# A change to a kernel

A Trainium2 kernel in raw Bass. Each change is traced through the code before it is run; then its result is given, and at the end why.

## The inputs

From the reference program:

~~~python
kernel_name = 'mk_pixart_seq_d2_seqx_r4_8d52cf'
~~~

The reference program's inputs, by name, type and shape:

~~~text
x: float32 [2, 1024, 256]
ctx_1024: float32 [2, 154, 256]
cond_1024: float32 [2, 256]
L0_xcond_Wq: float32 [256, 256]
L0_xcond_bq: float32 [256]
L0_xcond_Wkv: float32 [256, 512]
L0_xcond_bkv: float32 [512]
L0_xcond_Wp: float32 [256, 256]
L0_xcond_bp: float32 [256]
L0_xcond_Wss_q: float32 [256, 512]
L0_xcond_bss_q: float32 [512]
L0_xcond_Wss_kv: float32 [256, 512]
L0_xcond_bss_kv: float32 [512]
L1_xcond_ln_gamma: float32 [256]
L1_xcond_ln_beta: float32 [256]
L1_xcond_Wq: float32 [256, 256]
L1_xcond_Wk: float32 [256, 256]
L1_xcond_Wv: float32 [256, 256]
L1_xcond_router_W: float32 [768, 3]
L1_xcond_router_b: float32 [3]
L1_xcond_e_w1: float32 [3, 768, 512]
L1_xcond_e_b1: float32 [3, 512]
L1_xcond_e_w2: float32 [3, 512, 256]
L1_xcond_e_b2: float32 [3, 256]
L1_xcond_gate_w1: float32 [768, 256]
L1_xcond_gate_b1: float32 [256]
L1_xcond_gate_w2: float32 [256, 256]
L1_xcond_gate_b2: float32 [256]
L1_xcond_out_w: float32 [256, 256]
L1_xcond_out_b: float32 [256]
~~~

## The kernel

This version passes the check below. Parts that the changes do not touch are left out, as marked.

~~~python
from contextlib import ExitStack
import numpy as np
import concourse.bass as bass
from concourse import mybir
F32 = mybir.dt.float32
F32R = mybir.dt.float32r
I32 = mybir.dt.int32
ALU = mybir.AluOpType
ACT = mybir.ActivationFunctionType
AXX = mybir.AxisListType.X
P = 128
B, LQ, D = 2, 1024, 256
LK = 154
NH, DH = 16, 16
KC = D // P
CT = 512
NC = B * LQ // CT
CPB = NC // B
TJ = CT // P
GH = 4
NG = NH // GH
NU = NG + 1
GR = NC * NG
KP = 160
KT = LK - P
E, RH = 3, 512
HB = E * RH // P
GB = D // P
M1 = HB + GB
W1N = M1 * P
SC1 = LK + E
EPS = 1e-5
TAIL3 = 96
PAIR = ((slice(0, 64), slice(64, 128)), (slice(64, 128), slice(0, 64)))
# ... lines 35 to 41 stand in the diff
    _at += _w
SMW = _at
SHAPES = {
# ... lines 45 to 52 left out
def build(nc, dram, out):
    ctx = ExitStack()
    with ctx:
        def sem(name):
            return ctx.enter_context(nc.semaphore(name))
        def sb(name, shape, dt=F32, where=ctx):
            return where.enter_context(nc.sbuf_tensor(name, list(shape), dt))
        pair = ctx.enter_context(nc.psum_tensor("pair", [P, 2, 512], F32))
        bank = [ctx.enter_context(nc.psum_tensor(f"bank{i}", [P, 512], F32)) for i in range(6)]
# ... lines 62 to 74 stand in the diff
        ctxt = sb("ctx_sb", (P, 3, D), F32, pre0)
# ... lines 76 to 81 stand in the diff
        raw.close()
        w2l = sb("w2l", (P, HB, D), F32R)
        b2 = sb("b2", (P, E, D))
        ab1 = sb("ab1", (P, M1, B))
        kq = sb("kq", (P, KC, B, SC1))
        vf = sb("vf", (P, KC, B, KP))
        vt = sb("vt", (P, KC, B, 32))
        mr = sb("mr", (P, B, E, LK))
        cr = sb("cr", (P, B, E))
# ... lines 91 to 95 left out
        def sm(name, i=0, n=1):
            return small[:, SM[name][0] + i:SM[name][0] + i + n]
        ops = ExitStack()
        ctxT = sb("ctxT_sb", (P, KC, B, KP), F32, ops)
        pw = sb("pw", (P, 3, KC, D), F32, ops)
        pk = sb("pk", (P, KC, B, KP), F32, ops)
        outb = sb("outb_sb", (P, D), F32, ops)
# ... lines 103 to 111 left out
        sb("place", (P, KC, W1N))
        l0 = ExitStack()
        KRW, KKW = GH * LK, GH * P
        keys_ = sb("keys", (P, B, NG, KRW + KKW + 2 * P), F32R, l0)
        kr, kk = keys_[:, :, :, 0:KRW], keys_[:, :, :, KRW:KRW + KKW]
        kt = keys_[:, :, :, KRW + KKW:KRW + KKW + 2 * P].rearrange("p b g (s n) -> p b g s n", s=2)
        bp = sb("bp_sb", (P, D), F32, l0)
        wp = sb("wp_sb", (P, KC, D), F32, l0)
        wqh = sb("wqh", (P, KC, NG, P), F32R, l0)
        wql = sb("wql", (P, KC, NG, P), F32R, l0)
        ssc = sb("ssc", (P, 8, B), F32, l0)
        vmain = sb("vmain", (P, B, NH, 32), F32, l0)
        vtail = sb("vtail", (P, B, NG, P), F32, l0)
# ... lines 125 to 128 left out
        nm = sb("nm", (P, 2, TJ, P), F32R, l0)
        rz = sb("rz", (P, NH), F32, l0)
        warm = sb("warm", (P, 1), F32, l0)
        csilu = sb("csilu", (P, KC, B), F32, l0)
# ... lines 133 to 150 stand in the diff
        mh, ml, mt = m_[:, :, 0, :], m_[:, :, 1, :], m_[0:TAIL3, :, 2, :]
        gw2 = sb("gw2_sb", (P, KC, D), F32, l1)
# ... lines 153 to 176 left out
        hs = sb("hs", (P, 3, 2, CT), F32R, l1)
        l1.close()
# ... lines 179 to 194 stand in the diff
        pj_d, qh_r, ql_r = sem("proj_done"), sem("qh_ready"), sem("ql_ready")
        s1_d, mx_d, nm_d = sem("rowscores_done"), sem("max_done"), sem("shift_added")
        st_d, ex_d, av_d, u_r = sem("keyscores_done"), sem("exp_done"), sem("av_done"), sem("u_ready")
        uz_d, z_r, zt_d, zt_r = sem("uz_done"), sem("z_ready"), sem("zt_done"), sem("zt_ready")
        wp_d, xb_r, x1_r = sem("wp_done"), sem("xb_ready"), sem("x1_ready")
        m_mm, mt_r, m_h, m_l = sem("m_mm"), sem("tail_keys_copied"), sem("m_hi"), sem("m_lo")
        l_r, l_t, nf_r, nh_r, nl_r = sem("l_ready"), sem("l_taken"), sem("nxf_ready"), sem("nxh_ready"), sem("nxl_ready")
        sc_d, nm1_r, e1_d, pn_r, w_t = sem("sc_done"), sem("nmx_ready"), sem("e1_done"), sem("pn_ready"), sem("w_taken")
        wh_r, w_r, lg_r, le_r, pr_r = sem("wh_ready"), sem("w_ready"), sem("lg_ready"), sem("le_ready"), sem("pr_ready")
        h_mm, h_r, g_mm, gz_r, th_r = sem("h_mm"), sem("h_ready"), sem("g_mm"), sem("gz_ready"), sem("th_ready")
        w2_r, hh_r, hl_r = sem("w2_split"), sem("hidden_hi"), sem("hidden_lo")
        y_mm, y_r, f_r, o_r = sem("y_mm"), sem("y_used"), sem("delta_ready"), sem("out_ready")
# ... lines 207 to 228 stand in the diff
                fill = [()] * 6
                first = list(front1(0))
                if c > 0 and gi < 2:
                    fill = [(s,) for t in (0, 1) for s in tile_steps(TJ * (c - 1) + 2 * gi + t)]
# ... lines 233 to 248 left out
                for i in () if c and gi < 2 else (2, 5) if gi == 2 else (0, 2, 4, 5) if c == 0 or gi == 3 and prep < len(PREP) - 6 else (0, 2, 5):
                    if i == (5 if gi == 2 else 2) and c >= CPB:
                        fill[i] += (("m", 2 * (c - CPB) + gi - 2), ("m_taken", 2 * (c - CPB) + gi - 2))
# ... lines 252 to 257 stand in the diff
                order += [fill[5]]
                for step in order:
# ... lines 260 to 307 left out
        def l1_steps():
# ... lines 309 to 334 left out
            yield from products(NC - 1, HB - 2)
            yield from products(NC - 1, HB - 1)
# ... lines 337 to 342 stand in the diff
            return [B_F[0][:, :], B_F[1][:, :]] if c else B_S
# ... lines 344 to 346 left out
        def walk(steps, parts):
            for s in steps:
                if s[0] in parts:
                    parts[s[0]](*s[1:])
        block = ctx.enter_context(nc.Block())
        @block.sync
        def _(sp):
# ... lines 354 to 366 stand in the diff
                if n == 1:
                    sp.wait_ge(prep_r, len(OPS))
# ... lines 369 to 385 left out
        def _(pool):
            count = [0]
            def link(ins):
                count[0] += 1
# ... lines 390 to 414 stand in the diff
                for j in (2 * half, 2 * half + 1):
                    n = TJ * c + j
                    pool.wait_ge(ln_r, n + 1)
                    g_.tensor_tensor(x[:, n, :], x[:, n, :], bp[:], ALU.add).then_inc(xb_r, 1)
# ... lines 419 to 432 left out
            def piece(i):
                o = slice(256 * i, 256 * i + 256)
                pool.wait_ge(ld_b[i], 16)
                g_.tensor_copy(w1h[:, :, o], stage[1][:]).then_inc(w1_r, 1)
                pool.wait_ge(w1_r, 2 * i + 1)
                g_.tensor_tensor(w1l[:, :, o], stage[1][:], w1h[:, :, o], ALU.subtract).then_inc(w1_r, 1)
                if i + 1 < NW1:
# ... lines 440 to 447 stand in the diff
            pool.wait_ge(m_h, m_hi(MTAIL))
# ... lines 449 to 454 left out
            def final(n):
                pool.wait_ge(f_r, n + 1)
                g_.tensor_tensor(x[:, n, :], x[:, n, :], acc[:, n % TJ, :], ALU.add).then_inc(o_r, 1)
            walk(l1_steps(), {"hsplit": hsplit, "final": final, "ln_stats": lambda c: newton(NC + c)})
        @block.scalar
        def _(act):
            def load(dst, name):
# ... lines 462 to 486 stand in the diff
                if c:
                    act.wait_ge(xl_r, 2 * (c - 1) + half + 1)
                o = 2 * P * half
# ... lines 490 to 515 stand in the diff
                act.wait_ge(pj_d, g + 1)
                if g == 0:
                    act.wait_ge(xq_0, 2)
                if g >= 2:
                    act.wait_ge(st_d, (GH + 1) * (g - 1))
                for s_, (r, low) in enumerate(PAIR):
                    A(xq[r, g % 2, s_, :], B_P[g % 2][r, :], ACT.Identity,
                      bias=small[r, SM["bq"][0] + g % NG:SM["bq"][0] + g % NG + 1]).then_inc(qh_r, 1)
            def keys(g, k):
                n = (GH + 1) * g + k
                act.wait_ge(st_d, n + 1)
# ... lines 527 to 540 stand in the diff
            def ztr(n):
# ... lines 542 to 544 left out
                A(zt[:, n % 2, :, :], tok_bank(n, 1)[:, 0:D].rearrange("p (k n) -> p k n", k=KC), ACT.Copy).then_inc(zt_r, 1)
            def mpiece(n):
# ... lines 547 to 549 left out
                src = M_BANK[n]
# ... lines 551 to 581 left out
            def hidden(c, m):
                n = M1 * c + HORD.index(m)
                act.wait_ge(h_mm, n + 1)
                if m >= HB:
                    if c:
                        act.wait_ge(g_mm, TJ * c)
                    dst = hg[:, m - HB, :]
                else:
# ... lines 590 to 592 left out
                    dst = hid[:, q % 2, :]
                A(dst, B_H[n % 2][:, :], ACT.Silu, bias=ab1[:, m, c // CPB:c // CPB + 1]).then_inc(h_r, 1)
            def gate(n):
                act.wait_ge(gz_r, n + 1)
                if n >= TJ:
# ... lines 598 to 604 stand in the diff
        def _(dve):
            V = nc.vector
            count = [0]
            def link(ins):
                count[0] += 1
                ins.then_inc(dch, 1)
                dve.wait_ge(dch, count[0])
            def stats(tiles):
# ... lines 613 to 643 left out
            def xsplit(c, half):
                o = slice(2 * P * half, 2 * P * half + 2 * P)
                dve.wait_ge(xf_r, KC * (2 * c + half + 1))
                if c:
                    dve.wait_ge(pj_d, NG * c)
# ... lines 649 to 654 stand in the diff
            rsqrt(TJ, 3)
# ... lines 656 to 658 left out
            def adaln(half):
                dve.wait_ge(ss_mm, 2 - half)
                for i in (4 * half, 4 * half + 2):
                    ins = V.scalar_tensor_tensor(ssc[:, i:i + 2, :], SS_BANK[half][:, B * i:B * (i + 2)].rearrange("p (m b) -> p m b", b=B),
                                                 1.0 if i % 4 == 0 else 0.0, sm("bss", i, 2).unsqueeze(2).broadcast_to([P, 2, B]),
# ... lines 664 to 728 stand in the diff
                stats([(j, x[:, TJ * c + j, :]) for j in (2 * half, 2 * half + 1)])
            def chunk_rsqrt(c):
                guess().then_inc(rg_r, 1)
            def rows(g, q):
# ... lines 733 to 747 left out
            def uz(n):
# ... lines 749 to 753 left out
                V.tensor_tensor(z[:, n % 2, :].rearrange("p (h d) -> p h d", h=NH), heads[:, :, 0:DH],
                                rz[:].unsqueeze(2).broadcast_to([P, NH, DH]), ALU.mult).then_inc(z_r, 1)
            def wproj(n):
                dve.wait_ge(wp_d, n + 1)
                dve.wait_ge(xb_r, n + 1)
# ... lines 759 to 766 stand in the diff
                elif t[0] == "anchor_t":
                    m0 = 4 * t[1]
                    w = min(4, M1 - m0)
                    ins = V.tensor_tensor(ab1[:, m0:m0 + w, :], src[:, 0:32 * w].rearrange("p (m c) -> p m c", m=w)[:, :, 0:B],
                                          sm("b1", m0, w).unsqueeze(2).broadcast_to([P, w, B]), ALU.add)
# ... lines 772 to 786 stand in the diff
                    w = 2 - t[1]
                    dve.wait_ge(ld["outb"], 16)
                    ins = V.tensor_tensor(b2[:, 2 * t[1]:2 * t[1] + w, :], src[:, 0:w * D].rearrange("p (e n) -> p e n", e=w),
                                          outb[:].unsqueeze(1).broadcast_to([P, w, D]), ALU.add)
                else:
                    ins = V.tensor_tensor(cr[:], src[:, 0:B * E].rearrange("p (b e) -> p b e", b=B),
                                          sm("rb", 0, E).unsqueeze(1).broadcast_to([P, B, E]), ALU.add)
                ins.then_inc(prep_r, 1)
# ... lines 795 to 903 left out
            def final(n):
                c, j = divmod(n, TJ)
                dve.wait_ge(y_r, TJ * (E * c + E - 1) + j + 1)
                dve.wait_ge(th_r, n + 1)
                V.scalar_tensor_tensor(acc[:, j, :], th[:, j, :], 1.0, acc[:, j, :], ALU.add, ALU.mult).then_inc(f_r, 1)
# ... lines 909 to 915 stand in the diff
        @block.tensor
        def _(pe):
            mm = nc.tensor.matmul
            def same(column):
                return column.broadcast_to([P, P])
            def passes(dst, terms, first=True, last=True, free=False):
                for i, (a, b_) in enumerate(terms):
                    ins = mm(dst, a, b_, start=first and i == 0, stop=last and i == len(terms) - 1,
                             skip_group_check=free)
                return ins
# ... lines 926 to 935 stand in the diff
                w = P if t < 2 else 64
# ... lines 937 to 944 left out
            def xt(c, half):
                bank_ = ln_bank(c, half)
                if (c, half) != (0, 1):
                    take_tok(xf_r, KC * (2 * c + half + 1))
                for j in (2 * half, 2 * half + 1):
                    pe.wait_ge(ln_r, TJ * c + j + 1)
                    for k in range(KC):
                        ins = nc.tensor.transpose(bank_[:, 2 * P * k + P * (j % 2):2 * P * k + P * (j % 2) + P],
                                                  lnt[:, j, P * k:P * k + P], ident[:])
# ... lines 954 to 986 stand in the diff
                terms = [(wqh[:, k, gi, :], xh[:, k, :]), (wqh[:, k, gi, :], xl[:, k, :]), (wql[:, k, gi, :], xh[:, k, :])]
# ... lines 988 to 990 left out
            def rows(g, q):
# ... lines 992 to 999 stand in the diff
                    pe.wait_ge(mx_d, n)
# ... lines 1001 to 1004 left out
            def shift(g):
# ... lines 1006 to 1011 left out
            def keys(g, k):
# ... lines 1013 to 1038 stand in the diff
                for j in range(GH):
                    pe.wait_ge(ex_d, (GH + 1) * g + j + 1)
# ... lines 1041 to 1072 left out
            def prep(n):
# ... lines 1074 to 1088 left out
                elif t[0] == "w2":
                    pe.wait_ge(ld_a[4 + t[1]], 16)
                    pe.wait_ge(ld["outw"], 16)
# ... lines 1092 to 1097 stand in the diff
                    pe.wait_ge(ld["pwk" if t[0] == "pk" else "pwv"], 16)
                    ins = passes(bk_[:, 0:B * KP], [(w[:, k, P * t[1]:P * t[1] + P], ctxT[:, k].rearrange("p b n -> p (b n)"))
# ... lines 1100 to 1190 left out
            def part(c, m):
# ... lines 1192 to 1196 left out
                for j in range(TJ):
                    if r == 0 and q and j % 2 == 0:
                        pe.wait_ge(y_r, TJ * (E * c + e - 1) + j + 2)
                    hi, lo = hs[:, q % 3, 0, P * j:P * j + P], hs[:, q % 3, 1, P * j:P * j + P]
                    ins = passes(y_tile(j), [(hi, w2h[:, m, :]), (lo, w2h[:, m, :]), (hi, w2l[:, m, :])],
                                 first=r == 0 and j % 2 == 0, last=r == 3, free=True)
# ... lines 1203 to 1209 stand in the diff
def laid_out(v):
# ... lines 1211 to 1213 left out
    x, ctx_, cond = f("x"), f("ctx_1024"), f("cond_1024")
    zeros = lambda *s: np.zeros(s, x.dtype)
# ... lines 1216 to 1223 left out
    bk, low, one = cols(twice(bkv[None, :D])[0]), (p % 32 >= DH)[:, None], (p % 32 == DH)[:, None]
    a["small"] = np.concatenate([np.asarray(v, dtype=np.float32) for v in (
# ... lines 1226 to 1243 stand in the diff
    a["ctxT"] = cT
    a["wss"] = chunks(np.concatenate([f("L0_xcond_Wss_q"), f("L0_xcond_Wss_kv")], axis=1)).reshape(P, KC, 8, P)
# ... lines 1246 to 1260 left out
    dram = {n: nc.dram_tensor(f"in_{n}", s, F32, kind="ExternalInput").ap() for n, s in SHAPES.items()}
# ... lines 1262 to 1265 left out
~~~

## The check

Each version is built for the chip and then run in the instruction-level simulator with its race detector on. The run must end, and the outputs must be finite and agree with the reference within bounds. A version can fail by a data race, a semaphore race, a deadlock, NaN or inf, wrong values, a read of memory that it has not written, or a refusal by the build. The simulator fills memory that was never written with NaN and refuses most reads of bytes that still belong to an earlier tile.

## Change 1, to the kernel above

~~~diff
--- before.py
+++ after.py
@@ -35,7 +35,7 @@
 SM = {}
 _at = 0
 for _n, _w in (("cond", KC * B), ("bss", 8), ("bq", NG), ("bk", NG), ("gamma", KC), ("beta", KC),
-               ("b1", M1), ("rb", E), ("bkl", NG), ("bkh", NG), ("m0", 1), ("m1", 1), ("m26", 1),
+               ("b1", M1), ("rb", E), ("bkl", NG), ("bkh", NG), ("m0", 1), ("m1", 1), ("mvt", GH),
                ("mrow", GH), ("mkey", 2), ("mtail", 2 * GH), ("rwn", KC * E),
                ("rwa", KC * E), ("rwe", KC * E), ("eb2", KC * E), ("cond4", KC * 32)):
     SM[_n] = (_at, _at + _w)
@@ -62,13 +62,16 @@
         B_S, B_P, B_ST, B_U, B_TOK = [pair[:, i, :] for i in range(2)], bank[0:2], bank[2:4], bank[4], bank[5]
         B_Y, B_G, B_SC, B_H, B_F = B_S, bank[0], bank[1], bank[2:4], bank[4:6]
         SS_BANK = [B_U, B_P[1]]
-        K_BANK = [B_ST[0], B_ST[1], B_P[0], B_P[1]]
-        V_BANK = [B_U, B_TOK, B_ST[0], B_ST[1]]
+        V_BANK = [B_U, B_TOK]
         M_BANK = [B_TOK] * 4 + [(B_H[0], B_H[1], B_G)[n % 3] for n in range(8)]
         x = sb("x_sb", (P, NC * TJ, D))
         small = sb("small_sb", (P, SMW))
         ident = sb("ident_sb", (P, P))
         negI = sb("negI", (P, P), F32R)
+        early = ExitStack()
+        zeros = sb("zeros", (P, 512), F32R, early)
+        kc1 = sb("kc1", (P, NG, 2, KP), F32R, early)
+        early.close()
         w1h = sb("w1h", (P, KC, W1N), F32R)
         w1l = sb("w1l", (P, KC, W1N), F32R)
         pre0 = ExitStack()
@@ -76,6 +79,7 @@
         vtf = sb("vtf", (P, D), F32, pre0)
         bv = sb("bv_sb", (P, D), F32, pre0)
         xkv = sb("xkv", (P, KC, B, KP), F32, pre0)
+        wk = sb("wk_sb", (P, KC, NG, P), F32, pre0)
         pre0.close()
         raw = ExitStack()
         w2 = sb("w2", (P, HB, D), F32, raw)
@@ -133,18 +137,20 @@
         outw = sb("outw_sb", (P, KC, D), F32, l0)
         pre = ExitStack()
         wss = sb("wss_sb", (P, KC, 8, P), F32, pre)
-        wk = sb("wk_sb", (P, KC, NG, P), F32, pre)
+        xkv4 = sb("xkv4", (P, KC, B, GH, 32), F32, pre)
+        kc0 = sb("kc0", (P, NG, 2, KP), F32R, pre)
+        wq = sb("wq_sb", (P, KC, NG, P), F32, pre)
+        pre.close()
+        pt = sb("pt", (P, GH + 1, CT), F32, l0)
+        u = sb("u", (P, NU, CT), F32, l0)
+        xq = sb("xq", (P, 2, 2, CT), F32R, l0)
+        pre = ExitStack()
         wv = sb("wv_sb", (P, KC, D), F32, pre)
-        wq = sb("wq_sb", (P, KC, NG, P), F32, pre)
-        xkv4 = sb("xkv4", (P, KC, B, GH, 32), F32, pre)
-        klo = sb("klo", (P, 2, B, LK), F32R, pre)
-        kc = sb("kc", (P, NG, 2, B, KP), F32R, pre)
+        klo = sb("klo", (P, 2, LK), F32R, pre)
         pre.close()
-        xq = sb("xq", (P, 2, 2, CT), F32R, l0)
         z = sb("z", (P, 2, D), F32, l0)
         zt = sb("zt", (P, 2, KC, P), F32, l0)
-        pt = sb("pt", (P, GH + 1, CT), F32, l0)
-        u = sb("u", (P, NU, CT), F32, l0)
+        kc = (kc0, kc1)
         l0.close()
         l1 = ExitStack()
         m_ = sb("m_ev", (P, B, 3, W1N), F32R, l1)
@@ -179,16 +185,17 @@
         ld = {n: sem(f"ld_{n}") for n in SHAPES if n not in ("x", "wss", "w1n", "w1a", "ew2T")}
         ld_ss = [sem("ld_wss_q"), sem("ld_wss_kv")]
         ld_x = [sem(f"ld_x{c}") for c in range(NC)]
-        NW1 = W1N // 256
+        NW1, PIECE0 = W1N // 256, 2
         PE_PIECES = [("w1a", i) for i in range(4)] + [("ew2T", i) for i in range(3)]
         ld_a, ld_b = [sem(f"ld_piece{i}") for i in range(7)], [sem(f"ld_w1n{i}") for i in range(NW1)]
         stored = sem("stored")
-        kc_0, xq_0 = sem("key_pads_cleared"), sem("query_low_rows_cleared")
+        kc_0, xq_0, warm_r = sem("key_pads_cleared"), sem("query_low_rows_cleared"), sem("zeros_ready")
         silu_d, ss_mm, ss_r = sem("silu_done"), sem("ss_mm"), sem("ss_ready")
         zeroed, neg_r, wq_r = sem("zeroed"), sem("neg_ready"), sem("wq_split")
         cl_r, cl_t, xkv_r, x4_r, ones_r = sem("ctx_ln"), sem("ctx_t"), sem("xkv_ready"), sem("xkv4_ready"), sem("ones_ready")
         kg1_r = sem("lo_rows_hi")
         k_mm, kh_r, kg_r, v_mm, v_r = sem("k_mm"), sem("kh_ready"), sem("kg_ready"), sem("v_mm"), sem("v_ready")
+        vf_r = sem("value_features_ready")
         kr_r, kk_r, kt_r = sem("row_keys_ready"), sem("key_blocks_ready"), sem("key_tails_ready")
         prep_mm, prep_r, w1_r = sem("prep_mm"), sem("prep_ready"), sem("w1_split")
         ln_r, ln_t, xf_r, xh_r, xl_r = sem("ln_ready"), sem("ln_taken"), sem("xf_ready"), sem("xh_ready"), sem("xl_ready")
@@ -207,22 +214,19 @@
         rg_r, rs_r = sem("rsqrt_guess"), sem("rsqrt_ready")
         dch, pch = sem("vector_chain"), sem("pool_chain")
         ANCHOR = [[("anchor", i), ("anchor_t", i)] for i in range(4)]
-        OPS = [("pk", 0), ("v", 0), ("pk", 1), ("v", 1), ("kq", 0), ("b2", 0), ("kq", 1), ("b2", 1)]
+        OPS = [("pk", 0), ("v", 0), ("pk", 1), ("v", 1), ("kq", 0), ("kq", 1), ("b2", 0), ("b2", 1)]
         W2P = [[("w2", i, hf) for hf in range(2)] for i in range(3)]
-        PREP = OPS + [*ANCHOR[0], ("mr", 0), *ANCHOR[1], ("mr", 1), *ANCHOR[2], ("cr",), *ANCHOR[3],
+        PREP = OPS + [("k1", 0), ("k1", 1), *ANCHOR[0], ("mr", 0), *ANCHOR[1], ("mr", 1), *ANCHOR[2], ("cr",), *ANCHOR[3],
                       *W2P[0], *W2P[1], *W2P[2]]
         PI = {t: n for n, t in enumerate(PREP)}
         def tile_steps(n):
             return ("uz", n), ("zt", n), ("wp", n)
         def l0_steps():
-            yield from (("proj", 0, 0), ("proj", 0, 1))
-            for q in range(TJ):
-                yield ("rows", 0, q)
-                yield ("val", q)
-            yield ("shift", 0)
-            yield from (("proj", 1, 0), ("proj", 1, 1))
-            yield ("place", 1)
-            prep = 0
+            yield from (("kc", 0), ("kr", 0, 0), ("proj", 0, 0), ("proj", 0, 1), ("kc", 1), ("wq", 1))
+            yield from (("rows", 0, 0), ("val", 0), ("prep", 0), ("kk", 0, 0), ("rows", 0, 1), ("kc", 2), ("prep", 1))
+            yield from (("rows", 0, 2), ("kc", 3), ("prep", 2), ("rows", 0, 3), ("val", 1), ("kr", 0, 1), ("prep", 3))
+            yield from (("shift", 0), ("proj", 1, 0), ("proj", 1, 1), ("kk", 0, 1), ("prep", 4), ("prep", 5))
+            prep = 6
             for g in range(GR):
                 c, gi = divmod(g, NG)
                 n, m = g + 1, g + 2
@@ -252,6 +256,9 @@
                     elif prep < len(PREP):
                         fill[i] += (("prep", prep),)
                         prep += 1
+                if g in (2, 3):
+                    for i in range(3):
+                        fill[2 * i] += (("second", 3 * (g - 2) + i),)
                 more = n < GR
                 order = [("keys", g, 0), more and ("rows", n, 0), ("keys", g, 1), fill[0], ("keys", g, 2), more and ("rows", n, 1), ("keys", g, 3), fill[1], ("keys", g, 4), more and ("rows", n, 2), fill[2], m < GR and ("proj", m, 0), more and ("rows", n, 3), fill[3], ("av", g), fill[4], more and ("shift", n), m < GR and ("proj", m, 1)] if gi != 2 else [
                          ("keys", g, 0), more and ("rows", n, 0), ("keys", g, 1), fill[0], ("keys", g, 2), more and ("rows", n, 1), ("keys", g, 3), fill[1], ("keys", g, 4), more and ("rows", n, 2), fill[2], more and ("rows", n, 3), fill[3], ("av", g), fill[4], more and ("shift", n), m < GR and ("proj", m, 0), m < GR and ("proj", m, 1)]
@@ -337,6 +344,8 @@
         LAST = TJ * (NC - 1)
         def tok_bank(n, step):
             return B_TOK if n < LAST else (B_TOK, B_U)[(3 * (n - LAST) + step) % 2]
+        def key_psum(gi):
+            return B_ST[gi % 2][:, 0:LK]
         def ln_bank(c, half):
             return B_S[0] if (c, half) == (0, 1) else B_TOK
         def feat(c):
@@ -354,13 +363,21 @@
             def load(dst, name):
                 sp.dma_start(dst, dram[name]).then_inc(ld[name], 16)
             load(small[:], "small")
-            for half in (1, 0):
-                sp.dma_start(wss[:, :, 4 * half:4 * half + 4, :], dram["wss"][:, :, 4 * half:4 * half + 4, :]).then_inc(ld_ss[half], 16)
-                if half:
-                    load(wk[:], "wk")
+            sp.dma_start(wss[:, :, 4:8, :], dram["wss"][:, :, 4:8, :]).then_inc(ld_ss[1], 16)
+            load(ident[:], "ident")
+            load(wk[:], "wk")
+            sp.dma_start(wss[:, :, 0:4, :], dram["wss"][:, :, 0:4, :]).then_inc(ld_ss[0], 16)
+            load(wq[:], "wq")
             load(wv[:], "wv")
             load(bv[:], "bv")
+            load(ctxT[:], "ctxT")
+            load(pw[:, 1], "pwk")
+            load(pw[:, 2], "pwv")
+            load(pw[:, 0], "pwqT")
+            load(outw[:], "outw")
+            load(outb[:], "outb")
             load(wp[:], "wp")
+            load(bp[:], "bp")
             for c in range(1, NC):
                 sp.dma_start(x[:, TJ * c:TJ * c + TJ, :], dram["x"][:, TJ * c:TJ * c + TJ, :]).then_inc(ld_x[c], 16)
             for n, (name, i) in enumerate(PE_PIECES):
@@ -390,25 +407,27 @@
                 ins.then_inc(pch, 1)
                 pool.wait_ge(pch, count[0])
             g_ = nc.gpsimd
+            g_.memset(kc0[:, :, :, LK:KP].bitcast(F32), 0.0).then_inc(kc_0, 1)
+            g_.memset(kc1[:, :, :, LK:KP].bitcast(F32), 0.0).then_inc(kc_0, 1)
+            pool.wait_ge(kc_0, 2)
+            g_.memset(xq[64:P, :, 0, :].bitcast(F32), 0.0).then_inc(xq_0, 1)
+            pool.wait_ge(xq_0, 1)
+            g_.memset(xq[0:64, :, 1, :].bitcast(F32), 0.0).then_inc(xq_0, 1)
+            pool.wait_ge(xq_0, 2)
             g_.memset(nm[:].bitcast(F32), 0.0).then_inc(zeroed, 1)
-            g_.memset(kc[:, :, :, :, LK:KP].bitcast(F32), 0.0).then_inc(kc_0, 1)
             link(g_.memset(vmain[:], 0.0))
             g_.memset(vmain[:, :, :, DH:DH + 1], 1.0).then_inc(zeroed, 1)
             g_.memset(vtail[:], 0.0).then_inc(zeroed, 1)
             pool.wait_ge(zeroed, 3)
             pool.wait_ge(ld["small"], 16)
-            for j in range(GH):
-                r = slice(32 * j, 32 * j + 32)
-                link(g_.tensor_copy(vtail[r, :, :, 32 * j + DH:32 * j + DH + 1].rearrange("p b g o -> p (b g) o"),
-                                    small[r, SM["m26"][0]:SM["m26"][1]].unsqueeze(1).broadcast_to([32, B * NG, 1])))
-            pool.wait_ge(ss_mm, 2)
-            g_.memset(xq[GH * 16:P, :, 0, :].bitcast(F32), 0.0).then_inc(xq_0, 1)
-            pool.wait_ge(xq_0, 1)
-            g_.memset(xq[0:GH * 16, :, 1, :].bitcast(F32), 0.0).then_inc(xq_0, 1)
-            pool.wait_ge(xq_0, 2)
+            link(g_.tensor_copy(vtail[:].rearrange("p b g (j n) -> p (b g) j n", j=GH)[:, :, :, DH:DH + 1],
+                                sm("mvt", 0, GH).unsqueeze(1).unsqueeze(3).broadcast_to([P, B * NG, GH, 1])))
             g_.tensor_copy(kq[:, :, :, LK:SC1], sm("rwn", 0, KC * E).rearrange("p (k e) -> p k e", k=KC)
                            .unsqueeze(2).broadcast_to([P, KC, B, E])).then_inc(ones_r, 1)
             pool.wait_ge(ones_r, 1)
+            pool.wait_ge(xkv_r, KC * B)
+            g_.tensor_copy(xkv4[:].rearrange("p k b a n -> p (k b) a n"), xkv[:, :, :, P:KP].rearrange("p k b n -> p (k b) n")
+                           .unsqueeze(2).broadcast_to([P, KC * B, GH, 32])).then_inc(x4_r, 1)
             def xb(c, half):
                 if (c, half) == (0, 0):
                     pool.wait_ge(ld["bp"], 16)
@@ -440,8 +459,12 @@
                     pool.wait_ge(w1_r, 2 * i + 2)
                     pool.dma_start(stage[1][:], dram["w1n"][:, :, 256 * (i + 1):256 * (i + 2)]).then_inc(ld_b[i + 1], 16)
             def av(g):
-                if g < NW1:
-                    piece(g)
+                if g == PIECE0 + 2:
+                    pool.wait_ge(kr_r, 3 * GH)
+                    pool.wait_ge(kk_r, 3 * GH)
+                    pool.wait_ge(kt_r, 6)
+                if 0 <= g - PIECE0 < NW1:
+                    piece(g - PIECE0)
             pool.wait_ge(ln_t, 2)
             pool.dma_start(stage[1][:], dram["w1n"][:, :, 0:256]).then_inc(ld_b[0], 16)
             walk(l0_steps(), {"xt": xb, "keys": first_xb, "av": av, "rsqrt": newton, "ln_stats": lambda c: newton(NC + c)})
@@ -462,25 +485,16 @@
                 act.dma_start(dst, dram[name]).then_inc(ld[name], 16)
             load(ctxt[:], "ctx")
             act.dma_start(x[:, 0:TJ, :], dram["x"][:, 0:TJ, :]).then_inc(ld_x[0], 16)
-            load(ident[:], "ident")
-            load(wq[:], "wq")
             A = nc.scalar.activation
             act.wait_ge(ld["small"], 16)
             A(csilu[:], small[:, 0:KC * B].rearrange("p (k b) -> p k b", k=KC), ACT.Silu).then_inc(silu_d, 1)
-            load(bp[:], "bp")
-            load(ctxT[:], "ctxT")
-            load(pw[:, 0], "pwqT")
-            load(pw[:, 1], "pwk")
-            load(pw[:, 2], "pwv")
-            load(outw[:], "outw")
-            load(outb[:], "outb")
+            A(warm[:], sm("bq"), ACT.Exp)
             act.wait_ge(ss_r, 1)
             act.wait_ge(cl_t, 1)
-            for k in range(KC):
-                for b in range(B):
-                    for dst, o, w in ((0, P * b, P), (P, B * P + 32 * b, 32)):
-                        A(xkv[:, k, b, dst:dst + w], B_S[k][:, o:o + w], ACT.Identity, bias=ssc[:, 6 + k, b:b + 1],
-                          scale=ssc[:, 4 + k, b:b + 1]).then_inc(xkv_r, 1)
+            for b in range(B):
+                for k in range(KC):
+                    A(xkv[:, k, b, :], B_S[k][:, KP * b:KP * b + KP], ACT.Identity, bias=ssc[:, 6 + k, b:b + 1],
+                      scale=ssc[:, 4 + k, b:b + 1]).then_inc(xkv_r, 1)
             def xt(c, half):
                 b = c // CPB
                 act.wait_ge(ln_t, 2 * c + half + 1)
@@ -490,26 +504,51 @@
                 for k in range(KC):
                     A(xf[:, k, o:o + 2 * P], ln_bank(c, half)[:, 2 * P * k:2 * P * k + 2 * P], ACT.Identity, bias=ssc[:, 2 + k, b:b + 1],
                       scale=ssc[:, k, b:b + 1]).then_inc(xf_r, 1)
-            for gi in range(NG):
+            def key_parts(b, gi, src):
+                if b == 0 and gi >= 2:
+                    act.wait_ge(kg_r, gi - 1)
+                elif b:
+                    act.wait_ge(kg_r, NG + gi // 2 if gi >= 2 else NG - 1 + gi)
+                if b and gi == 3:
+                    act.wait_ge(prep_r, 1 + PI[("k1", 0)])
+                A(klo[:, gi % 2], src, ACT.Identity, bias=sm("bkl", gi), scale=sm("m1")).then_inc(kg1_r, 1)
+                for s_, (r, low) in enumerate(PAIR):
+                    A(kc[b][low, gi, s_, 0:LK], src[r], ACT.Identity, bias=small[r, SM["bkh"][0] + gi:SM["bkh"][0] + gi + 1],
+                      scale=small[r, SM["m0"][0]:SM["m0"][1]]).then_inc(kh_r, 1)
+            def kc_(gi):
                 act.wait_ge(k_mm, gi + 1)
-                k4 = K_BANK[gi][:, 0:B * KP].rearrange("p (b n) -> p b n", b=B)[:, :, 0:LK]
-                if gi >= 2:
-                    act.wait_ge(kg_r, gi - 1)
-                A(klo[:, gi % 2], k4, ACT.Identity, bias=sm("bkl", gi), scale=sm("m1")).then_inc(kg1_r, 1)
-                for s_, (r, low) in enumerate(PAIR):
-                    A(kc[low, gi, s_, :, 0:LK], k4[r], ACT.Identity, bias=small[r, SM["bkh"][0] + gi:SM["bkh"][0] + gi + 1],
-                      scale=small[r, SM["m0"][0]:SM["m0"][1]]).then_inc(kh_r, 1)
-                if gi == 1:
-                    act.wait_ge(ss_r, 2)
-                    xt(0, 0)
-                    xt(0, 1)
-            A(warm[:], sm("bq"), ACT.Exp)
-            def blocks(b):
-                act.wait_ge(kc_0, 1)
-                act.wait_ge(kg_r, NG)
+                key_parts(0, gi, key_psum(gi))
+            def blocks(b, part):
+                g0, g1 = ((0, 1), (1, NG))[part]
+                act.wait_ge(kc_0, 2)
+                act.wait_ge(kg_r, g1)
                 for j in range(GH):
-                    A(kk[:, b, :, P * j:P * j + P], kc[:, :, j // 2, b, 0:P], ACT.Copy, scale=sm("mkey", j % 2)).then_inc(kk_r, 1)
-            blocks(0)
+                    A(kk[:, 0, g0:g1, P * j:P * j + P], kc0[:, g0:g1, j // 2, 0:P], ACT.Copy, scale=sm("mkey", j % 2)).then_inc(kk_r, 1)
+            def second(j):
+                if j < GH:
+                    act.wait_ge(kg_r, NG + 2)
+                    act.wait_ge(prep_r, 1 + PI[("k1", 1)])
+                    A(kk[:, 1, :, P * j:P * j + P], kc1[:, :, j // 2, 0:P], ACT.Copy, scale=sm("mkey", j % 2)).then_inc(kk_r, 1)
+            def prep(n):
+                t, src = PREP[n], B_TOK
+                if t[0] not in ("pk", "v", "kq", "k1"):
+                    return
+                act.wait_ge(prep_mm, n + 1)
+                v4 = src[:, 0:B * KP].rearrange("p (b n) -> p b n", b=B)
+                if t[0] == "pk":
+                    A(pk[:, t[1]], v4, ACT.Copy).then_inc(prep_r, 1)
+                elif t[0] == "kq":
+                    A(kq[:, t[1], :, 0:LK], v4[:, :, 0:LK], ACT.Copy, scale=D ** -0.5).then_inc(prep_r, 1)
+                elif t[0] == "v":
+                    A(vf[:, t[1]], v4, ACT.Copy).then_inc(vf_r, 1)
+                    act.wait_ge(vf_r, t[1] + 1)
+                    A(vt[:, t[1]], v4[:, :, P:KP], ACT.Copy).then_inc(prep_r, 1)
+                else:
+                    for gi in (2 * t[1], 2 * t[1] + 1):
+                        key_parts(1, gi, v4[:, gi % 2, 0:LK])
+            act.wait_ge(ss_r, 2)
+            xt(0, 0)
+            xt(0, 1)
             def proj(g, k):
                 if k < KC - 1:
                     return
@@ -527,14 +566,15 @@
                 if k == 0 and g:
                     act.wait_ge(av_d, g)
                 if n == 0:
-                    act.wait_ge(v_r, 2 * B)
+                    act.wait_ge(v_r, B)
                 A(pt[:, k, :], B_ST[n % 2][:, :], ACT.Exp, scale=DH ** -0.5).then_inc(ex_d, 1)
             def av(g):
                 c = g // NG
                 act.wait_ge(av_d, g + 1)
                 if g == 0:
-                    act.wait_ge(kr_r, B)
-                    act.wait_ge(kt_r, B)
+                    act.wait_ge(kr_r, 2 * GH)
+                    act.wait_ge(kt_r, 4)
+                    act.wait_ge(wq_r, 4)
                 if g >= NU:
                     act.wait_ge(uz_d, TJ * ((g - NU) // NG + 1))
                 A(u[:, g % NU, :], B_U[:, :], ACT.Copy).then_inc(u_r, 1)
@@ -598,7 +638,7 @@
                     act.wait_ge(o_r, n - TJ + 1)
                 A(th[:, n % TJ, :], gz[:, n % 2, :], ACT.Tanh, scale=0.5).then_inc(th_r, 1)
             first = {"m_taken": mpiece, "nxf": nxf_, "exp": exp, "wsplit": wsplit, "router": router}
-            walk(l0_steps(), {"xt": xt, "place": blocks, "proj": proj, "keys": keys, "av": av, "zt": ztr, **first})
+            walk(l0_steps(), {"xt": xt, "kc": kc_, "kk": blocks, "second": second, "prep": prep, "proj": proj, "keys": keys, "av": av, "zt": ztr, **first})
             walk(between_steps(), {"zt": ztr, **first})
             walk(l1_steps(), {"nxf": nxf_, "exp": exp, "wsplit": wsplit, "router": router, "hidden": hidden, "gate": gate})
         @block.vector
@@ -649,6 +689,7 @@
                 V.tensor_copy(xh[:, :, o], xf[:, :, o]).then_inc(xh_r, 1)
                 dve.wait_ge(xh_r, 2 * c + half + 1)
                 V.tensor_tensor(xl[:, :, o], xf[:, :, o], xh[:, :, o], ALU.subtract).then_inc(xl_r, 1)
+            V.memset(zeros[:].bitcast(F32), 0.0).then_inc(warm_r, 1)
             link(V.memset(mv[:], 1.0))
             dve.wait_ge(ld["ctx"], 16)
             stats([(TJ + t, ctxt[0:P if t < 2 else 64, t, :]) for t in range(3)])
@@ -664,65 +705,71 @@
                                                  ALU.add, ALU.add)
                 ins.then_inc(ss_r, 1)
             dve.wait_ge(ld["small"], 16)
-            adaln(1)
             dve.wait_ge(ld_x[0], 16)
             stats([(j, x[:, j, :]) for j in range(TJ)])
+            adaln(1)
             rsqrt(0, TJ)
             norm(0, 0)
             norm(0, 1)
-            dve.wait_ge(ld["wq"], 16)
-            V.tensor_copy(wqh[:], wq[:]).then_inc(wq_r, 1)
-            dve.wait_ge(wq_r, 1)
-            V.tensor_tensor(wql[:], wq[:], wqh[:], ALU.subtract).then_inc(wq_r, 1)
             adaln(0)
+            def wq_split(part):
+                o = slice(0, 1) if part == 0 else slice(1, NG)
+                dve.wait_ge(ld["wq"], 16)
+                V.tensor_copy(wqh[:, :, o], wq[:, :, o]).then_inc(wq_r, 1)
+                dve.wait_ge(wq_r, 2 * part + 1)
+                V.tensor_tensor(wql[:, :, o], wq[:, :, o], wqh[:, :, o], ALU.subtract).then_inc(wq_r, 1)
+            wq_split(0)
+            xsplit(0, 0)
+            xsplit(0, 1)
             dve.wait_ge(ld["ident"], 16)
             V.tensor_scalar(negI[:], ident[:], -1.0, None, ALU.mult).then_inc(neg_r, 1)
-            dve.wait_ge(xkv_r, 2 * KC * B)
-            for k in range(KC):
-                ins = V.tensor_copy(xkv4[:, k, :, :, :], xkv[:, k, :, P:KP].unsqueeze(2).broadcast_to([P, B, GH, 32]))
-            ins.then_inc(x4_r, 1)
-            for gi in range(NG):
-                dve.wait_ge(kh_r, 2 * gi + 2)
-                dve.wait_ge(kg1_r, gi + 1)
-                k4 = K_BANK[gi][:, 0:B * KP].rearrange("p (b n) -> p b n", b=B)[:, :, 0:LK]
+            dve.wait_ge(kc_0, 2)
+            def key_low(b, gi, src):
+                n = NG * b + gi
+                dve.wait_ge(kh_r, 2 * n + 2)
+                dve.wait_ge(kg1_r, n + 1)
                 for s_, (r, low) in enumerate(PAIR):
-                    ins = V.scalar_tensor_tensor(kc[r, gi, s_, :, 0:LK], k4[r], small[r, SM["bk"][0] + gi:SM["bk"][0] + gi + 1],
+                    ins = V.scalar_tensor_tensor(kc[b][r, gi, s_, 0:LK], src[r], small[r, SM["bk"][0] + gi:SM["bk"][0] + gi + 1],
                                                  klo[r, gi % 2], ALU.add, ALU.subtract)
-                ins.then_inc(kg_r, 1)
-                if gi == 1:
-                    xsplit(0, 0)
-                    xsplit(0, 1)
-            dve.wait_ge(kg_r, NG)
-            dve.wait_ge(kc_0, 1)
-            def place(b):
+                return ins
+            def kc_(gi):
+                key_low(0, gi, key_psum(gi)).then_inc(kg_r, 1)
+            def row_keys(b, g0, g1, j):
+                V.tensor_scalar(kr[:, b, g0:g1, LK * j:LK * j + LK], kc[b][:, g0:g1, j // 2, 0:LK], sm("mrow", j), None,
+                                ALU.mult).then_inc(kr_r, 1)
+            def tail_keys(b, g0, g1, s_):
+                V.tensor_tensor(kt[:, b, g0:g1, s_, :].rearrange("p g (j n) -> p g j n", j=GH),
+                                kc[b][:, g0:g1, s_, P:KP].unsqueeze(2).broadcast_to([P, g1 - g0, GH, 32]),
+                                sm("mtail", GH * s_, GH).unsqueeze(1).unsqueeze(3).broadcast_to([P, g1 - g0, GH, 32]),
+                                ALU.mult).then_inc(kt_r, 1)
+            def place(b, part):
+                g0, g1 = ((0, 1), (1, NG))[part]
+                dve.wait_ge(kg_r, g1)
                 for j in range(GH):
-                    ins = V.tensor_scalar(kr[:, b, :, LK * j:LK * j + LK], kc[:, :, j // 2, b, 0:LK], sm("mrow", j), None, ALU.mult)
-                ins.then_inc(kr_r, 1)
+                    row_keys(0, g0, g1, j)
                 for s_ in range(2):
-                    ins = V.tensor_tensor(kt[:, b, :, s_, :].rearrange("p g (j n) -> p g j n", j=GH),
-                                          kc[:, :, s_, b, P:KP].unsqueeze(2).broadcast_to([P, NG, GH, 32]),
-                                          sm("mtail", GH * s_, GH).unsqueeze(1).unsqueeze(3).broadcast_to([P, NG, GH, 32]), ALU.mult)
-                ins.then_inc(kt_r, 1)
-            place(0)
-            def val(n):
-                b, tail = n % B, n // B
-                src = V_BANK[n]
-                if n == 0:
+                    tail_keys(0, g0, g1, s_)
+            def second(i):
+                dve.wait_ge(kg_r, NG + 2)
+                dve.wait_ge(prep_r, 1 + PI[("k1", 1)])
+                if i < GH:
+                    row_keys(1, 0, NG, i)
+                else:
+                    tail_keys(1, 0, NG, i - GH)
+            def val(b):
+                src = V_BANK[b]
+                if b == 0:
                     dve.wait_ge(ld["bv"], 16)
                     dve.wait_ge(zeroed, 3)
-                dve.wait_ge(v_mm, n + 1)
-                if not tail:
-                    V.tensor_tensor(vmain[:, b, :, 0:DH], src[:, 0:D].rearrange("p (h d) -> p h d", h=NH),
-                                    bv[:].rearrange("p (h d) -> p h d", h=NH), ALU.add).then_inc(v_r, 1)
-                else:
-                    link(V.tensor_tensor(vtf[:], src[:, 0:D], bv[:], ALU.add))
-                    for j in range(GH):
-                        r = slice(32 * j, 32 * j + 32)
-                        ins = V.tensor_scalar(vtail[r, b, :, 32 * j:32 * j + DH],
-                                              vtf[r, :].rearrange("p (g j d) -> p g j d", g=NG, j=GH)[:, :, j, :],
-                                              small[r, SM["m26"][0]:SM["m26"][1]], None, ALU.mult)
-                    ins.then_inc(v_r, 1)
-                    dve.wait_ge(v_r, n + 1)
+                    dve.wait_ge(ones_r, 1)
+                dve.wait_ge(v_mm, b + 1)
+                V.tensor_tensor(vmain[:, b, :, 0:DH], src[:, 0:D].rearrange("p (h d) -> p h d", h=NH),
+                                bv[:].rearrange("p (h d) -> p h d", h=NH), ALU.add)
+                link(V.tensor_tensor(vtf[:], src[:, D:2 * D], bv[:], ALU.add))
+                V.tensor_tensor(vtail[:, b, :, :].rearrange("p g (j n) -> p g j n", j=GH)[:, :, :, 0:DH],
+                                vtf[:].rearrange("p (g j d) -> p g j d", g=NG, j=GH),
+                                sm("mvt", 0, GH).unsqueeze(1).unsqueeze(3).broadcast_to([P, NG, GH, DH]),
+                                ALU.mult).then_inc(v_r, 1)
             def chunk_stats(c, half):
                 if half == 0:
                     dve.wait_ge(ld_x[c], 16)
@@ -759,8 +806,15 @@
                 V.tensor_tensor(x[:, n, :], tok_bank(n, 2)[:, 0:D], x[:, n, :], ALU.add).then_inc(x1_r, 1)
             def prep(n):
                 t = PREP[n]
+                if t[0] in ("pk", "v", "kq"):
+                    return
                 dve.wait_ge(prep_mm, n + 1)
                 src = B_TOK
+                if t[0] == "k1":
+                    dve.wait_ge(kh_r, 2 * (NG + 2 * t[1] + 2))
+                    key_low(1, 2 * t[1], src[:, 0:LK]).then_inc(kg_r, 1)
+                    key_low(1, 2 * t[1] + 1, src[:, KP:KP + LK]).then_inc(prep_r, 1)
+                    return
                 if t[0] == "anchor":
                     w = 32 * min(4, M1 - 4 * t[1])
                     ins = V.tensor_copy(anr[0:w, :], src[0:w, 0:P])
@@ -772,15 +826,6 @@
                 elif t[0] == "w2":
                     r = 4 * t[1] + 2 * t[2]
                     ins = V.tensor_copy(w2[:, r:r + 2, :], src[:, :].rearrange("p (r n) -> p r n", r=2))
-                elif t[0] == "pk":
-                    ins = V.tensor_copy(pk[:, t[1]], src[:, 0:B * KP].rearrange("p (b n) -> p b n", b=B))
-                elif t[0] == "kq":
-                    ins = V.tensor_scalar(kq[:, t[1], :, 0:LK], src[:, 0:B * KP].rearrange("p (b n) -> p b n", b=B)[:, :, 0:LK],
-                                          D ** -0.5, None, ALU.mult)
-                elif t[0] == "v":
-                    v4 = src[:, 0:B * KP].rearrange("p (b n) -> p b n", b=B)
-                    link(V.tensor_copy(vf[:, t[1]], v4))
-                    ins = V.tensor_copy(vt[:, t[1]], v4[:, :, P:KP])
                 elif t[0] == "mr":
                     ins = V.tensor_copy(mr[:, t[1]], src[:, 0:E * LK].rearrange("p (e n) -> p e n", e=E))
                 elif t[0] == "b2":
@@ -909,7 +954,7 @@
             front_parts = {"ln_stats": ln_stats, "ln": ln, "nxf": nxsplit, "score": score, "weights": weights, "wsplit": wsplit,
                            "router": router}
             out_parts = {"uz": uz, "wp": wproj, "m_taken": mpiece}
-            walk(l0_steps(), {"val": val, "place": place, "stats": chunk_stats, "rsqrt": chunk_rsqrt, "norm": norm, "split": xsplit, "rows": rows, "shift": shift, "prep": prep,
+            walk(l0_steps(), {"kc": kc_, "kr": place, "wq": wq_split, "second": second, "val": val, "stats": chunk_stats, "rsqrt": chunk_rsqrt, "norm": norm, "split": xsplit, "rows": rows, "shift": shift, "prep": prep,
                               **out_parts, **front_parts})
             walk(between_steps(), {**out_parts, **front_parts})
             walk(l1_steps(), {"gate": gate, "w2_split": w2_split, "hsplit": hsplit, "bias": bias, "sum": expert_sum, "final": final, **front_parts})
@@ -926,10 +971,18 @@
             def ss(half):
                 for m in range(4 * half, 4 * half + 4):
                     ins = passes(SS_BANK[half][:, B * m:B * m + B], [(wss[:, k, m, :], csilu[:, k, :]) for k in range(KC)])
+                    if m % 4 == 1:
+                        keep_warm(1)
                 ins.then_inc(ss_mm, 1)
+            def keep_warm(n):
+                for _ in range(n):
+                    mm(B_P[0][:, :], zeros[:, 0:P], zeros[:, :], start=True, stop=True)
+            pe.wait_ge(warm_r, 1)
+            keep_warm(13)
             pe.wait_ge(ld_ss[1], 16)
             pe.wait_ge(silu_d, 1)
             ss(1)
+            keep_warm(2)
             pe.wait_ge(ld["ident"], 16)
             for t in range(3):
                 pe.wait_ge(cl_r, t + 1)
@@ -954,33 +1007,34 @@
                 ins.then_inc(ln_t, 1)
             pe.wait_ge(ld_ss[0], 16)
             ss(0)
+            keep_warm(1)
+            def key_proj(b, gi, dst):
+                return passes(dst, [(wk[:, k, gi, :], xkv[:, k, b, :]) for k in range(KC)])
             pe.wait_ge(ld["wk"], 16)
-            pe.wait_ge(xkv_r, 2 * KC * B)
-            for g in range(NG):
-                passes(K_BANK[g][:, 0:B * KP],
-                       [(wk[:, k, g, :], xkv[:, k, :, :].rearrange("p b n -> p (b n)")) for k in range(KC)]).then_inc(k_mm, 1)
-                if g == 1:
-                    xt(0, 0)
-                    xt(0, 1)
-            def val(n):
-                b, tail = n % B, n // B
-                if n == 0:
+            pe.wait_ge(xkv_r, KC)
+            key_proj(0, 0, B_ST[0][:, 0:KP]).then_inc(k_mm, 1)
+            pe.wait_ge(xkv_r, KC * B)
+            xt(0, 0)
+            xt(0, 1)
+            key_proj(0, 1, B_ST[1][:, 0:KP]).then_inc(k_mm, 1)
+            def kc_(gi):
+                if gi >= 2:
+                    pe.wait_ge(kg_r, gi - 1)
+                    key_proj(0, gi, B_ST[gi % 2][:, 0:KP]).then_inc(k_mm, 1)
+            def val(b):
+                if b == 0:
                     pe.wait_ge(ld["wv"], 16)
                     pe.wait_ge(x4_r, 1)
                     pe.wait_ge(ss_r, 2)
-                elif n == 1:
+                else:
                     take_tok(v_r, 2)
-                else:
-                    pe.wait_ge(kg_r, n - 1)
-                passes(V_BANK[n][:, 0:D],
-                       [((xkv4[:, k, b, :, :].rearrange("p a n -> p (a n)") if tail else xkv[:, k, b, 0:P]), wv[:, k, :])
-                        for k in range(KC)]).then_inc(v_mm, 1)
+                passes(V_BANK[b][:, 0:D], [(xkv[:, k, b, 0:P], wv[:, k, :]) for k in range(KC)])
+                passes(V_BANK[b][:, D:2 * D], [(xkv4[:, k, b, :, :].rearrange("p a n -> p (a n)"), wv[:, k, :])
+                                               for k in range(KC)]).then_inc(v_mm, 1)
             def proj(g, k):
                 c, gi = divmod(g, NG)
-                if g == 0:
-                    pe.wait_ge(wq_r, 2)
                 if g < 2:
-                    pe.wait_ge(kg_r, g + 3)
+                    pe.wait_ge(wq_r, 2 * g + 2)
                 else:
                     pe.wait_ge(ql_r, 2 * (g - 1))
                 pe.wait_ge(xl_r, 2 * (c + 1))
@@ -992,8 +1046,8 @@
                 c, gi = divmod(g, NG)
                 n = TJ * g + q
                 pe.wait_ge(qh_r, 2 * g + 2)
-                if gi == 0 and q == 0 and c % CPB == 0:
-                    pe.wait_ge(kr_r, c // CPB + 1)
+                if q == 0 and g in (0, 1, GR // B):
+                    pe.wait_ge(kr_r, GH * (1 + g if g < 2 else 3))
                 if n == 0:
                     pe.wait_ge(xq_0, 2)
                 if n:
@@ -1013,26 +1067,26 @@
                 c, gi = divmod(g, NG)
                 b = c // CPB
                 n = (GH + 1) * g + k
-                if k == 0 and g % (NC * NG // B) == 0:
-                    pe.wait_ge(kk_r, GH * (b + 1))
+                if k == 0 and g in (0, 1, GR // B):
+                    pe.wait_ge(kk_r, GH * (1 + g if g < 2 else 3))
                 if k in (0, 2):
                     pe.wait_ge(ql_r, 2 * g + 1 + k // 2)
                 if n == 0:
-                    pe.wait_ge(v_r, 2 * B)
+                    pe.wait_ge(kg_r, NG)
                 if n >= 2:
                     pe.wait_ge(ex_d, n - 1)
                 if k < GH:
                     terms = [(kk[:, b, gi, P * k:P * k + P], xq[:, g % 2, k // 2, :])]
                 else:
-                    if g % (NC * NG // B) == 0:
-                        pe.wait_ge(kt_r, b + 1)
+                    if g in (0, 1, GR // B):
+                        pe.wait_ge(kt_r, 2 * (1 + g if g < 2 else 3))
                     terms = [(kt[:, b, gi, s, :], xq[:, g % 2, s, :]) for s in range(2)]
                 passes(B_ST[n % 2][:, :], terms).then_inc(st_d, 1)
             def av(g):
                 c, gi = divmod(g, NG)
                 b = c // CPB
                 if g == 0:
-                    pe.wait_ge(v_r, 2 * B)
+                    pe.wait_ge(v_r, B)
                     pe.wait_ge(ones_r, 1)
                 else:
                     pe.wait_ge(u_r, g)
@@ -1092,6 +1146,9 @@
                     for r in range(2):
                         o = P * (2 * t[2] + r)
                         ins = passes(bk_[:, D * r:D * r + D], [(st[:, k, o:o + P], outw[:, k, :]) for k in range(KC)])
+                elif t[0] == "k1":
+                    for gi in (2 * t[1], 2 * t[1] + 1):
+                        ins = key_proj(1, gi, bk_[:, KP * (gi % 2):KP * (gi % 2) + KP])
                 elif t[0] in ("pk", "v"):
                     pe.wait_ge(ld["ctxT"], 16)
                     w = pw[:, 1 if t[0] == "pk" else 2]
@@ -1203,7 +1260,7 @@
                 ins.then_inc(y_mm, 1)
             rows_parts = {"uz": uz, "zt": ztr, "wp": wproj, "m": mpiece}
             front_parts = {"nxt": nxt, "score": score, "wtr": wtr}
-            walk(l0_steps(), {"xt": xt, "val": val, "proj": proj, "rows": rows, "shift": shift, "keys": keys, "av": av, "prep": prep,
+            walk(l0_steps(), {"xt": xt, "kc": kc_, "val": val, "proj": proj, "rows": rows, "shift": shift, "keys": keys, "av": av, "prep": prep,
                               **rows_parts, **front_parts})
             walk(between_steps(), {**rows_parts, **front_parts})
             walk(l1_steps(), {"nxt": nxt, "score": score, "wtr": wtr, "hidden": hidden, "gate": gate, "part": part})
@@ -1226,18 +1283,17 @@
         chunks(cond.T).reshape(P, -1), cols(bss), cols(twice(f("L0_xcond_bq")[None])[0]), bk,
         cols(f("L1_xcond_ln_gamma")), cols(f("L1_xcond_ln_beta")), cols(w1r), rep(f("L1_xcond_router_b")),
         np.where(low, bk, 0), np.where(low, 0, bk) + one,
-        1 - low, low, (p % 32 < KT)[:, None],
+        1 - low, low, np.stack([(p // 32 == j) & (p % 32 < KT) for j in range(GH)], axis=1),
         np.stack([p // 32 == j for j in range(GH)], axis=1), np.stack([p // 32 % 2 == i for i in range(2)], axis=1),
         np.stack([(p // 32 % 2 == j % 2) & (j // 2 == s) for s in range(2) for j in range(GH)], axis=1),
         chunks(rw[0:D]).reshape(P, -1), chunks(rw[2 * D:]).reshape(P, -1),
         chunks(rw[D:2 * D]).reshape(P, -1), chunks(f("L1_xcond_e_b2").T).reshape(P, -1),
         np.pad(chunks(cond.T), ((0, 0), (0, 0), (0, 32 - B))).reshape(P, -1))], axis=1)
     a["ident"] = np.eye(P, dtype=np.float32)
-    ct = zeros(P, 3, D)
+    ct = zeros(3 * P, D)
     for b in range(B):
-        ct[:, b] = ctx_[b, 0:P]
-        ct[32 * b:32 * b + KT, 2] = ctx_[b, P:]
-    a["ctx"] = ct
+        ct[KP * b:KP * b + LK] = ctx_[b]
+    a["ctx"] = ct.reshape(3, P, D).transpose(1, 0, 2)
     cT = zeros(P, KC, B, KP)
     for b in range(B):
         cT[:, :, b, 0:LK] = chunks(ctx_[b].T)
~~~

### Trace

1. Hunks in order.
- `SM`: `m26` (1) becomes `mvt` (GH=4).
- PSUM lists: `K_BANK` goes, `V_BANK=[B_U,B_TOK]`. `zeros` and `kc1` share the start of `w1h`.
- `wk` moves into `pre0`. `kc0`, `xkv4`, `wq`, `wv`, `klo` are re-placed; `pt`, `u`, `xq` are reordered.
- Semaphores `warm_r`, `vf_r`; `PIECE0=2`.
- `OPS`/`PREP` reordered with `k1`; `l0_steps` prologue, `prep=6`, `second` at g 2, 3.
- SP takes loads from ACT. Pool: pads, `xq`, `vtail`, `xkv4`, late pieces.
- ACT: `key_parts`, `blocks`, `second`, `prep`. DVE: `wq_split`, `key_low`, `place`, `second`, `val`.
- PE: `keep_warm`, `key_proj`, `val`, new thresholds. Host: `mvt`, `ctx` packed at rows 160b.

2. Does `w1h` overwrite live data? `zeros` takes bytes 0-2048, `kc1` (4·2·160·4=5120) 2048-7168. `w1h` is 2·1792·4=14336, its k=1 half from 7168. Piece 0 (g=2) writes 0-1024 and 7168-8192, piece 1 (g=3) 1024-2048 and 8192-9216: only `zeros`. Its last reader is `keep_warm(1)` after `ss(0)`; PE issues `xt(0,*)` later, MATMULs complete in program order, and Pool has passed `pool.wait_ge(ln_t, 2)`. Piece 2 (g=4) meets `kc1`, after `kr_r` 12, `kk_r` 12, `kt_r` 6. Counts: `place` gives 4+4 to `kr_r` and 2+2 to `kt_r`, `blocks` 4+4 to `kk_r`; `second` i=0..3 adds 4 to each of `kr_r` and `kk_r`, i=4,5 adds 2. The totals are exactly 12, 12, 6.

3. `pre0` overlay: 3072+1024+1024+2560+4096=11776 bytes under `w2`/`w2l` of 12288. The late reader is `k1` (prep 8, 9) on PE. `w2` is first written by a `w2` prep, index 21 on, behind PE's prep chain. No neighbour beyond is touched.

4. `l0` overlay: `wss` 0-8192, `xkv4` 8192-10240, `kc0` 10240-15360, `wq` 15360-19456; then `pt` 0-10240, `u` 10240-20480, `xq` 20480-28672. First `pt` write: ACT waits `v_r` B=2, so PE has read `xkv4` in both `val` steps and `wss` before. First `u` write at av(0): `kr_r` 8, `kt_r` 4, `wq_r` 4, and ACT's own `kc0` reads come before the exps whose `ex_d` PE's av(0) waits for, ahead of the `av_d` 1 that ACT waits for. `xq` overlaps nothing, so Pool may clear it at once. `wv`/`klo` at 28672-31952 lie under `z`/`zt`, written from chunk 1. By then prep 9 is done if preps 8 and 9 fall in g=0 (slots 0,2,4,5 take 6,7,8,9). Peak goes from 33184 to 32768, so space does not grow here.

5. First keys. PE writes `B_ST[0]` for gi=0 after `xkv_r` 2; ACT loops b outside k, so both k of b=0 are there. gi=2 waits `kg_r` 1, gi=3 waits 2: DVE has left that bank. DVE `key_low` waits `kh_r` 2n+2 and `kg1_r` n+1, so ACT and DVE never read one bank together. `keys(0,0)` waits `kg_r` NG before reusing `B_ST`.

6. `k1`, the odd counts. n=4: ACT waits `kg_r` 3 (slot 0 last used by n=2); n=5: 4. DVE prep 8 waits `kh_r` 12, meaning ACT has finished both halves of B_TOK; it gives `kg_r` 5 and `prep_r` 9. n=6: `kg_r` 5. n=7: slot 1 was read by n=5, whose increment is `prep_r`; `act.wait_ge(prep_r, 1 + PI[("k1", 0)])` is 9, right. DVE prep 9 waits `kh_r` 16, gives `kg_r` 6, `prep_r` 10. `second` waits for both. There is no circular wait: ACT n=6 needs DVE prep 8, which needs only ACT n=5.

7. Can `prep_r`, now raised by ACT and DVE, be met by the wrong increment? Each PE prep takes B_TOK, whose previous consumer must have signalled. Sequence: prep 0,1,2 (ACT), `val(1)` with `take_tok(v_r, 2)`, prep 3, 4, 5 (ACT), 6, 7 (DVE). `val(1)` waits for prep 2's consumer; prep 3 waits `v_r` 2. Increment k+1 thus follows increment k. The body of `take_tok` is left out; its printed uses agree with this reading. `kq` reads `pk` at prep 4, after both `pk` increments.

8. Prologue deadlock trial. PE: proj 0 needs `wq_r` 2 and `xl_r` 2, both from DVE before its step `kc` 0. ACT `kc` 0 needs `k_mm` 1, issued before xt. DVE `kr` needs `kg_r` 1. rows(0,0) needs `kr_r` 4 and `qh_r` 2, neither behind it. kc 2, kc 3 need `kg_r` 1, 2 only. proj 1 needs `wq_r` 4 from `("wq", 1)`. All drain. The removed `kg_r` wait in `proj` guarded B_P as a key bank; B_P[1] now only held `ss(1)`, read by `adaln(1)` before any `wq_r`.

9. Warm matmuls: F32R `zeros` is written through `bitcast(F32)` and `warm_r` precedes its reads. They write B_P[0], while `ss` uses B_U and B_P[1]; nothing reads B_P[0] before proj 0 overwrites it with start. 512 fp32 columns fill one bank.

10. `val`: two groups share a bank, columns 0-256 and 256-512. The second start clears has_written bits, but the PSUM page of the Trainium skill says data stay, and the first group is closed. B_U was released by `ss_r` 2. `vtail` gets vtf·mvt at 32j+d, `mvt` being 1 only for p//32==j and p%32<26, equal to the old row-sliced form. Pool's ones go to column DH; DVE waits `zeroed` 3 and `ones_r`. `vtf` is rewritten by val(1) after val(0)'s read: PE's val(1) follows its wait for `mx_d` 3, which DVE raises behind that read, and DVE waits `v_mm` 2.

11. Host: row 160b+i holds context i; 320 rows = 2·128+64, matching `64` in tile 2. Columns `KP*b:KP*b+KP` of B_S then give each batch, zero rows giving finite LN. The `mvt` place in `small` matches `SM`. The copy into `xkv4` merges (k b) of `xkv` with strides 320 and 160: legal, in SBUF, and after `xkv_r` 4. No Pool operand is in PSUM.

12. Thresholds for b=1: GR/B=8, so g=8 waits `kr_r` 12, `kk_r` 12, `kt_r` 6. g=1 waits 8, 8, 4, covering groups 1-3. `sp` waits `prep_r` 8: `OPS` still ends with `b2`, and `k1` uses none of that memory. Pieces now end at g=8; the steps for m start at g=10. The readers of `w1h` and the place of `stage` are left out.

13. Forecast: no fault found. The riskiest access is piece 2 of `w1h` over `kc1`, closed by `pool.wait_ge(kk_r, 3 * GH)` with its two neighbours. Residual risk lies in left-out readers of `w1h`, `vf` and `kq`. A pass is expected.

Verdict before the run: it passes the check (chance of passing: 80 in 100).

### Result

The version failed with a data race.

~~~text
RaceCondition: Single-core race (core 0)
WRITE(nm) without proper synchronization with prior op WRITE(nm) which is Pool instruction #9, but this WRITE is only synchronized with Pool instructions through #8.
Prior Instruction I-113 :  PL Memset wait:S[query_low_rows_cleared]>=2 out=[dt.float32@nm_set:[[1024, 128], [1, 1024]]] mode=Const constant=0  update:S[zeroed]++1
Current Instruction I-1405 : DVE TensorReduce wait:S[rowscores_done]>=1 out=[dt.float32r@nm_set+16:[[1024, 128], [32, 4]]] in=[dt.float32@pair_set:[[1024, 128], [512, 2], [154, 2], [1, 154]]] op=AluOpType.max axis=AxisListType.X  update:S[max_done]++1
~~~

## Trying a fix

The DVE maximum into `nm` (I-1405) waits only for `rowscores_done`. Pool's `nm` clear (I-113), its #9, raises `zeroed`, while the maximum is ordered behind Pool only through #8. The chain is Pool's two `xq` clears, PE's `pe.wait_ge(xq_0, 2)` in `rows`, then `s1_d`. Change 1 moved those clears in front of `g_.memset(nm[:]...)`. Formerly they followed `pool.wait_ge(zeroed, 3)`, so the chain covered `nm`. It also put `("rows", 0, 0)` before `("val", 0)`, where DVE first waits `zeroed` 3. A late memset can erase a maximum. DVE needs the clear finished before its walk. Count 3 is needed because a wait for 1 could be met by another of the three `zeroed` increments. `vmain` and `vtail` keep their wait in `val`. Waiting beside `kc_0` preserves the early `xq` clears.

~~~diff
--- before.py
+++ after.py
@@ -725,4 +725,5 @@
             V.tensor_scalar(negI[:], ident[:], -1.0, None, ALU.mult).then_inc(neg_r, 1)
             dve.wait_ge(kc_0, 2)
+            dve.wait_ge(zeroed, 3)
             def key_low(b, gi, src):
                 n = NG * b + gi
~~~

DVE now stands behind all three `zeroed` increments before any `rows` step, so `nm` is cleared before its first maximum. Pool reaches those increments after waits on its own memsets only, so no circular wait arises. No count, address or space total changes, and the later wait in `val` is merely redundant. The remaining risk is a second fault hidden by this early stop, in the overlays, the shared `prep_r` count or left-out readers. Chance of passing: 72 in 100.

The patched version passed the check.

The run confirms that ordering DVE behind `zeroed` 3 closes the race; the patched version was not run on a chip. It cures the fault, keeps the early `xq` clears, and adds order behind the `vmain` and `vtail` clears. Returning the `nm` memset to Pool's front is another place, untested. Two corrections. Change 1 did not put `("rows", 0, 0)` before `("val", 0)`; the removed `yield ("rows", 0, q)` already preceded `yield ("val", q)`. Nor does the reason given for count 3 hold: the `nm` memset raises `zeroed` first, and each Q7 core takes Pool's instructions in order, so neither of the two later increments can come before it. A wait for 1 was not run.

## Why change 1 failed

The deciding rule is in the Trainium skill's architecture overview: the engines run in parallel and synchronize only through semaphores. A wait vouches for work up to the increments that it counts, not for a memset queued behind them.

Before the change the `nm` memset was Pool's first. Besides the chain through `xq_0`, DVE's `dve.wait_ge(kc_0, 1)` named the memset after it.

On a chip. A chip has no order here either, so a late memset could zero fresh maxima; how likely that is in time is not run.

The trace in hindsight. No step visited the moved `nm` memset. Step 1 summarised Pool's hunk as "pads, `xq`, `vtail`". Step 4 said that Pool "may clear it at once" of `xq`, looking only at overlap and not at what the earlier place of that clear had been ordering. Step 8 listed for rows(0,0) "`kr_r` 4 and `qh_r` 2" as a deadlock test and did not ask what orders DVE's write of `nm` in the same step. Step 10 noted "DVE waits `zeroed` 3" without asking whether `val(0)`, where that wait sits, comes early enough.

The diff showed the loss: `nm` went from before the `kc_0` memset to after both `kc_0` and both `xq_0` increments. Listing the printed DVE and PE waits that still reached past that memset would have left `zeroed`, `ones_r` and `x4_r` in `val` and later ones such as `ones_r` in PE's `av`, all after `rows(0,0)`. Step 13 was wrong in "no fault found" and in its forecast of a pass; it put the residual risk in left-out readers, while the lost order could be seen in printed lines. The space sums of steps 2 to 4 and the counts 12, 12, 6 hold, and the patched version passed with them unchanged.

To carry over. When a clear is moved later on one engine's queue, check each wait on increments it used to precede: those waits may have ordered the cleared buffer for its next writer, and its own semaphore may be waited on only after that write.
